# A change to a kernel

A Trainium2 kernel in raw Bass. Each change is traced through the code before it is run; then its result is given, and at the end why.

## The inputs

The reference program's inputs, by name, type and shape:

~~~text
L0_attn_x: float32 [4, 512, 256]
L0_attn_B: float32 [128, 256]
L0_attn_C: float32 [256, 128]
L0_attn_D: float32 [256]
L0_ffn_gate_w: float32 [8, 256]
L0_ffn_w1: float32 [8, 512, 256]
L0_ffn_w2: float32 [8, 256, 512]
L0_ffn_w3: float32 [8, 512, 256]
L0_c: float32 [4, 256]
L0_wmod: float32 [256, 1536]
~~~

## The kernel

This version passes the check below. Parts that the changes do not touch are left out, as marked.

~~~python
from contextlib import ExitStack
import concourse.bass as bass
from concourse import mybir
P = 128
BATCH, SEQ, D, NSTATE = 4, 512, 256, 128
E, I, TOPK = 8, 512, 2
TOKENS = BATCH * SEQ
TILES = TOKENS // P
PB = SEQ // P
KD = D // P
KI = I // P
SLOT_TILES = TOKENS * TOPK // P + E - 1
ALWAYS = TOKENS * TOPK // P + E // 2
W3 = KD * I
W2 = 2 * W3
WSTEP = W2 + KI * D
MROW = 3 * D
PIECES = 3
GROUPS = 4
ROWS = 4
EPS = 1e-5
JITTER2 = 0.02
FAR = -3.0e38
F32 = mybir.dt.float32
BF16 = mybir.dt.bfloat16
F16 = mybir.dt.float16
I32 = mybir.dt.int32
U32 = mybir.dt.uint32
ALU = mybir.AluOpType
ACT = mybir.ActivationFunctionType
AX_X = mybir.AxisListType.X
C_ID = 0
C_UP = C_ID + P
C_IOTA = C_UP + P
C_TOK = C_IOTA + P
C_TIE = C_TOK + 2 * TILES
C_TRASH = C_TIE + E
C_BEFORE = C_TRASH + 1
C_END = C_BEFORE + E * E
def build(nc, x_in, bT_in, c_in, dT_in, gw_in, w_in, cond_in, wmod_in, const_in, out):
    ctx = ExitStack()
    with ctx:
        def sb(name, cols, dt=F32):
            return ctx.enter_context(nc.sbuf_tensor(name, [P, cols], dt))
        def sem(name):
            return ctx.enter_context(nc.semaphore(name))
        h2_dram = nc.dram_tensor("h2_gb_rows", (TOKENS, 2 * D), F32, kind="Internal").ap()
        mod_dram = nc.dram_tensor("mod_rows", (BATCH, 3 * D), F32, kind="Internal").ap()
# ... lines 49 to 53 left out
        c_nat = sb("c_nat", KD * NSTATE)
        dT = sb("dT", KD)
        gw = sb("gw", KD * E)
        cond = sb("cond", KD * BATCH)
        cond_silu = sb("cond_silu", KD * BATCH)
        WC = KD * BATCH
        mod_col = sb("mod_col", 5 * WC)
        gate_tmp = sb("gate_tmp", 2 * WC)
        ga_d = sb("ga_d", WC)
        mod_row = sb("mod_row", 2 * MROW)
        row_tmp = sb("row_tmp", 2 * D)
        mod_all = sb("mod_all", BATCH * 3 * D)
        c_ga = sb("c_ga", BATCH * D)
        diag = sb("diag", BATCH * D)
        stats = sb("stats", PB * 6)
        mean_var = sb("mean_var", PB * 2)
        var_eps = sb("var_eps", PB)
        rstd = sb("rstd", PB)
        stats2 = sb("stats2", PB * 6)
        mean_var2 = sb("mean_var2", PB * 2)
        var_eps2 = sb("var_eps2", PB)
        minus_mean2 = sb("minus_mean2", PB)
        rstd2 = sb("rstd2", PB)
        shift2 = sb("shift2", PB)
        minus_half = sb("minus_half", PB)
        work = sb("work", 4 * PB * D)
        xhat = work[:, 0:PB * D]
        xhat2 = work[:, PB * D:2 * PB * D]
        hT = work[:, 2 * PB * D:3 * PB * D]
        h2T = work[:, 3 * PB * D:4 * PB * D]
        c_scaled = xhat2
        stateT = sb("stateT", SEQ)
        h2 = sb("h2", PB * D)
        R = PB * E
        TE = TILES * E
        NP = TOPK * TILES
        logit = sb("logit", 2 * TE)
        logit_abs = sb("logit_abs", TE)
        top = sb("top", NP)
        tie = sb("tie", TE)
        tie_max = sb("tie_max", TILES)
        pick = sb("pick", 2 * TE)
        below = sb("below", 2 * TE)
        scale = sb("scale", TE)
        keep = sb("keep", 2 * TE)
        expo = sb("expo", 2 * TE)
        expo_sum = sb("expo_sum", NP)
        gate = sb("gate", NP)
        both = sb("both", TE, BF16)
        upper_b = sb("upper_b", P, BF16)
        ones_b = sb("ones_b", P, BF16)
        slot_of = sb("slot_of", TE)
        slot_pick = sb("slot_pick", 2 * TE)
        slot = sb("slot", NP)
        slot_i = sb("slot_i", NP, I32)
        lo_i = sb("lo_i", NP, I32)
        hi_i = sb("hi_i", NP, I32)
        lo_h = sb("lo_h", NP, F16)
        lo_hot = sb("lo_hot", NP * P, F16)
        cnt_i = sb("cnt_i", E, I32)
        tiles_i = sb("tiles_i", E, I32)
        tiles_of = sb("tiles_of", E)
        tiles_before = sb("tiles_before", E * E)
        first_slot = sb("first_slot", E)
        end_tile = sb("end_tile", E)
        hi_h = sb("hi_h", NP, F16)
        gate_hi = sb("gate_hi", NP, F16)
        gate_lo = sb("gate_lo", NP, F16)
        gate_rest = sb("gate_rest", NP)
        iota_h = sb("iota_h", P, F16)
        past = sb("past", SLOT_TILES * E)
        expert_f = sb("expert_f", SLOT_TILES)
# ... lines 126 to 128 left out
        warm_in = sb("warm_in", 512, BF16)
        HV = 3 * SLOT_TILES
        hi_hot = sb("hi_hot", NP * SLOT_TILES, F16)
        hi_val = wmod[:, :].bitcast(F16)[:, 0:NP * HV]
        slot_tab = sb("slot_tab", HV)
        slot_gate = sb("slot_gate", SLOT_TILES)
# ... lines 135 to 138 left out
        to_now = sb("to_now", 1, U32)
        rows = [work[:, 2 * n * D:2 * (n + 1) * D] for n in range(ROWS)]
        rest = work[:, 2 * ROWS * D:]
        rowsT = rest[:, 0:KD * P]
        y_gated = rest[:, KD * P:KD * P + D]
        silu = rest[:, 2 * D:2 * D + I]
        act_ = rest[:, 2 * D + I:2 * D + 2 * I]
        actT = rest[:, 2 * D + 2 * I:2 * D + 2 * I + KI * P]
        ident = const[:, C_ID:C_ID + P]
        bank = [ctx.enter_context(nc.psum_tensor(f"bank{n}", [P, 512], F32)) for n in range(8)]
        xhatT_ps = bank[0:2]
# ... lines 150 to 186 left out
        col_b_ready = sem("mod_cols_b_psum_ready")
        modcol_done = sem("mod_cols_done")
        ga_d_ready = sem("ga_times_D_ready")
        c_scaled_ready = sem("c_scaled_ready")
# ... lines 191 to 200 left out
        hT_ready = sem("hT_ready")
        state_ps_ready = sem("state_psum_ready")
        state_ready = sem("state_ready")
        attn_ready = sem("attn_psum_ready")
        x1_ready = sem("x1_ready")
        xhat2_ready = sem("xhat2_ready")
        h2_scaled = sem("h2_scaled")
        h2_ready = sem("h2_ready")
        h2T_ps_ready = sem("h2T_psum_ready")
        h2T_ready = sem("h2T_ready")
        logits_ready = sem("logits_psum_ready")
        logits_out = sem("logits_copied")
        h2_stored = sem("h2_rows_stored")
        gb_stored = sem("gb_rows_stored")
        x1_stored = sem("x1_stored_to_output")
        both_ready = sem("both_choices_ready")
        dve_done = sem("vector_step_done")
        below_ready = sem("distances_ready")
        expo_ready = sem("exponentials_ready")
        rank_ready = sem("ranks_psum_ready")
        count_ready = sem("expert_totals_ready")
        lo_hot_ready = sem("slot_in_tile_one_hots_ready")
        tok_vals_ready = sem("token_values_ready")
        table_ps_ready = sem("slot_table_psum_ready")
        from_ready = sem("rows_to_fetch_ready")
# ... lines 226 to 242 left out
        UNROLL = 4
        LAST = ALWAYS - 1
        HEAD = 2 + (LAST - 2) % UNROLL
        assert UNROLL == ROWS and (LAST - HEAD) % UNROLL == 0
        MORE = range(ALWAYS, SLOT_TILES)
        def slots_used(engine):
            return engine.value_load(tiles_used[0:1, 0:1], min_val=0, max_val=SLOT_TILES)
        @block.sync
        def _(sp):
            def x_rows(ap, b, n):
                return ap[b * SEQ:(b + n) * SEQ, :].rearrange("(j p) d -> p j d", p=P)
            def tiles(t, b, n):
                return t[:, b * PB * D:(b + n) * PB * D].rearrange("p (j d) -> p j d", d=D)
            def load_piece(n):
                part = WSTEP // PIECES
                sp.dma_start(w[:, bass.ds(n * part, part)], w_in[:, bass.ds(n * part, part)]).then_inc(w_loaded, 16)
            half = KD * MROW
            sp.dma_start(cond[:, :], cond_in).then_inc(cond_loaded, 16)
            sp.dma_start(tiles(x, 0, 1), x_rows(x_in, 0, 1)).then_inc(x_first_loaded, 16)
            sp.dma_start(wmod[:, 0:half], wmod_in[:, 0:half]).then_inc(wmod_a_loaded, 16)
            sp.dma_start(const[:, :], const_in).then_inc(const_loaded, 16)
            sp.dma_start(c_nat[:, :], c_in).then_inc(small_loaded, 16)
            sp.dma_start(bT[:, :], bT_in).then_inc(small_loaded, 16)
            sp.dma_start(dT[:, :], dT_in).then_inc(small_loaded, 16)
            sp.dma_start(gw[:, :], gw_in).then_inc(small_loaded, 16)
            sp.dma_start(wmod[:, half:2 * half], wmod_in[:, half:2 * half]).then_inc(wmod_b_loaded, 16)
            sp.dma_start(tiles(x, 1, 1), x_rows(x_in, 1, 1)).then_inc(x_second_loaded, 16)
            sp.dma_start(tiles(x, 2, 2), x_rows(x_in, 2, 2)).then_inc(x_rest_loaded, 16)
            sp.wait_ge(modrow_done, 1)
            sp.dma_start(mod_dram, mod_row[0:BATCH, MROW:2 * MROW]).then_inc(mod_stored, 16)
            sp.wait_ge(mod_stored, 16)
            sp.dma_start(mod_all[:, :], mod_dram.rearrange("(a b) c -> a (b c)", a=1).to_broadcast((P, BATCH * MROW)))\
                .then_inc(mod_spread, 16)
            sp.wait_ge(mod_spread, 16)
            with sp.Fori(0, BATCH) as b:
                sp.dma_start(h2_dram[bass.ds(b * SEQ, SEQ), D:2 * D].rearrange("(j p) d -> p j d", p=P),
                             mod_all[:, bass.ds(b * MROW + 2 * D, D)].unsqueeze(1).to_broadcast((P, PB, D)))\
                    .then_inc(gb_stored, 16)
            load_piece(0)
            with sp.Fori(0, BATCH) as b:
                sp.wait_ge(x1_ready, 2 * b + 2)
                sp.dma_start(out[bass.ds(b * SEQ, SEQ), :].rearrange("(j p) d -> p j d", p=P),
                             x[:, bass.ds(b * (PB * D), PB * D)].rearrange("p (j d) -> p j d", d=D))\
                    .then_inc(x1_stored, 16)
                sp.wait_ge(h2_ready, b + 1)
                sp.dma_start(h2_dram[bass.ds(b * SEQ, SEQ), 0:D].rearrange("(j p) d -> p j d", p=P),
                             h2[:, :].rearrange("p (j d) -> p j d", d=D)).then_inc(h2_stored, 16)
            with sp.Fori(1, PIECES * E) as n:
                sp.wait_ge(w_loaded, 16 * n)
                load_piece(n)
        NG = NP // GROUPS
        CHOICE_PARTS = ((0, TILES - PB), (TILES - PB, TILES))
        def by_tile(ap, g):
            return ap[:, g * NG:(g + 1) * NG].unsqueeze(2).to_broadcast((P, NG, SLOT_TILES))
        def tile_hots(g):
            return hi_hot[:, g * NG * SLOT_TILES:(g + 1) * NG * SLOT_TILES].rearrange("p (n s) -> p n s", s=SLOT_TILES)
        def tile_values(g, m):
            vals = hi_val[:, g * NG * HV:(g + 1) * NG * HV].rearrange("p (n v) -> p n v", v=HV)
            return vals[:, :, m * SLOT_TILES:(m + 1) * SLOT_TILES]
        @block.gpsimd
        def _(pool):
            pool.memset(warm_in[:, :], 1.0).then_inc(warm_set, 1)
            pool.memset(minus_half[:, :], -0.5).then_inc(consts_set, 1)
            pool.memset(ones_b[:, :], 1.0).then_inc(consts_set, 1)
            pool.wait_ge(consts_set, 2)
            def power1(b):
                pool.wait_ge(var_ready, b + 1)
                pool.tensor_tensor(rstd[:, :], var_eps[:, :], minus_half[:, :], ALU.pow).then_inc(rstd_ready, 1)
            def power2(b):
                pool.wait_ge(var2_ready, b + 1)
                pool.tensor_tensor(rstd2[:, :], var_eps2[:, :], minus_half[:, :], ALU.pow).then_inc(rstd2_ready, 1)
                pool.wait_ge(rstd2_ready, b + 1)
                pool.tensor_tensor(shift2[:, :], minus_mean2[:, :], rstd2[:, :], ALU.mult).then_inc(shift2_ready, 1)
            def row(b, m):
                return mod_all[:, b * MROW + m * D:b * MROW + (m + 1) * D].unsqueeze(1).to_broadcast((P, PB, D))
            h2_tiles = h2[:, :].rearrange("p (j d) -> p j d", d=D)
            def scale_h2(b):
                pool.wait_ge(xhat2_ready, PB * (b + 1))
                if b:
                    pool.wait_ge(h2_stored, 16 * b)
                pool.tensor_tensor(h2_tiles, xhat2.rearrange("p (j d) -> p j d", d=D), row(b, 1), ALU.mult)\
                    .then_inc(h2_scaled, 1)
            def shift_h2(b):
                pool.wait_ge(h2_scaled, b + 1)
                pool.tensor_tensor(h2_tiles, h2_tiles, row(b, 0), ALU.add).then_inc(h2_ready, 1)
            power1(0)
            power1(1)
            power1(2)
            power2(0)
            pool.wait_ge(mod_spread, 16)
            for b in range(1, BATCH):
                if b + 2 < BATCH:
                    power1(b + 2)
                scale_h2(b - 1)
                power2(b)
                shift_h2(b - 1)
            scale_h2(BATCH - 1)
            shift_h2(BATCH - 1)
            for g in range(GROUPS):
                pool.wait_ge(hots_ready, g + 1)
                for m, val in enumerate((gate_hi, gate_lo)):
                    pool.tensor_tensor(tile_values(g, m + 1), tile_hots(g), by_tile(val, g), ALU.mult)\
                        .then_inc(gate_vals_ready, 1)
            copies = pool.alloc_register("index_copies")
            def copy_index(now, table, s, count):
                pool.tensor_copy(now, table[:, bass.ds(s, 1)]).then_inc(idx_ready, 1)
                if count is None:
                    pool.reg_add(copies, copies, 1)
                    count = copies
                pool.wait_ge(gb_stored, 16 * BATCH)
                pool.wait_ge(idx_ready, count)
            def fetch(s, h, count=None):
                copy_index(from_now[:, h:h + 1], row_from, s, count)
                pool.indirect_dma_start(rows[h], None, h2_dram,
                                        bass.IndirectOffsetOnAxis(ap=from_now[:, h:h + 1], axis=0))\
                    .then_inc(rows_loaded[h], 16)
            def add_back(s, count=None):
                pool.wait_ge(y_gated_ready, s + 1)
                copy_index(to_now[:, :], row_to, s, count)
                pool.indirect_dma_start(out, bass.IndirectOffsetOnAxis(ap=to_now[:, :], axis=0), y_gated,
                                        None, compute_op=ALU.add).then_inc(y_added, 16)
            pool.wait_ge(from_ready, 1)
            pool.wait_ge(h2_stored, 16 * BATCH)
            pool.wait_ge(x1_stored, 16 * BATCH)
            fetch(0, 0, 1)
            fetch(1, 1, 2)
            fetch(2, 2, 3)
            pool.wait_ge(table_ready, 1)
            done = 3
            for s in range(1, HEAD):
                fetch(s + 2, (s + 2) % ROWS, done + 1)
                if s >= 2:
                    pool.wait_ge(y_added, 16 * (s - 1))
                add_back(s - 1, done + 2)
                done += 2
            pool.reg_mov(copies, done)
            with pool.Fori(0, (LAST - HEAD) // UNROLL - 1) as r:
                s0 = r * UNROLL + HEAD
                for u in range(UNROLL):
# ... lines 382 to 386 left out
            def finish(s_now, last, copies_made):
                for s in range(s_now, last + 2):
                    if s + 2 <= last and last == LAST:
                        fetch(s + 2, (s + 2) % ROWS, copies_made + 1)
                        copies_made += 1
                    pool.wait_ge(y_added, 16 * (s - 1))
                    add_back(s - 1, copies_made + 1)
                    copies_made += 1
                pool.wait_ge(y_added, 16 * (last + 1))
                return copies_made
            used = slots_used(pool)
            done = finish(s0, LAST, done)
            with pool.If(used > ALWAYS):
                for s in MORE:
                    fetch(s, s % ROWS, done + 1)
# ... lines 402 to 404 left out
        def _(act):
            act.wait_ge(cond_loaded, 16)
            act.activation(cond_silu[:, :], cond[:, :], ACT.Silu).then_inc(cond_done, 1)
            def modulate(b):
                for k in range(KD):
                    act.wait_ge(xhatT_ready, KD * b + k + 1)
                    act.activation(hT[:, k * SEQ:(k + 1) * SEQ], xhatT_ps[k][:, :], ACT.Identity,
                                   bias=mod_col[:, k * BATCH + b:k * BATCH + b + 1],
                                   scale=mod_col[:, WC + k * BATCH + b:WC + k * BATCH + b + 1]).then_inc(hT_ready, 1)
            def state(b):
                act.wait_ge(state_ps_ready, b + 1)
                act.activation(stateT[:, :], state_ps[:, :], ACT.Tanh).then_inc(state_ready, 1)
            def normalize2(b):
                act.wait_ge(shift2_ready, b + 1)
                for q in range(PB):
                    act.activation(xhat2[:, q * D:(q + 1) * D], x[:, (b * PB + q) * D:(b * PB + q + 1) * D], ACT.Identity,
                                   bias=shift2[:, q:q + 1], scale=rstd2[:, q:q + 1]).then_inc(xhat2_ready, 1)
            def modulate2(b):
                for k in range(KD):
                    act.wait_ge(h2T_ps_ready, b + 1)
                    act.activation(h2T[:, k * SEQ:(k + 1) * SEQ], h2T_ps[k][:, :], ACT.Identity,
                                   bias=mod_col[:, 3 * WC + k * BATCH + b:3 * WC + k * BATCH + b + 1],
                                   scale=mod_col[:, 4 * WC + k * BATCH + b:4 * WC + k * BATCH + b + 1]).then_inc(h2T_ready, 1)
            act.wait_ge(row_a_ready, 1)
            act.activation(mod_row[0:BATCH, 2 * D:3 * D], row_a_ps[1][0:BATCH, 0:D], ACT.Copy).then_inc(row_a_done, 1)
            act.wait_ge(modcol_done, 1)
            modulate(0)
            def diagonals(b):
                for k in range(KD):
                    last = act.activation(diag[:, b * D + k * P:b * D + (k + 1) * P], ident, ACT.Copy,
                                          scale=ga_d[:, k * BATCH + b:k * BATCH + b + 1])
                last.then_inc(diag_ready, 1)
            def copy_c_ga(n):
                act.wait_ge(c_ga_ps_ready, n + 1)
                act.activation(c_ga[:, n * 512:(n + 1) * 512], c_ga_ps[n][:, :], ACT.Copy).then_inc(c_ga_ready, 1)
            act.wait_ge(const_loaded, 16)
            act.wait_ge(ga_d_ready, 1)
# ... lines 442 to 446 left out
                diagonals(b)
            for b in range(BATCH):
                if b + 1 < BATCH:
                    act.wait_ge(attn_ready, 2 * (b + 1))
                    modulate(b + 1)
                    state(b + 1)
                if b == 1:
                    act.wait_ge(modcol_done, 2)
                if b >= 2:
                    act.wait_ge(logits_ready, b - 1)
                if b >= 1:
                    modulate2(b - 1)
                    act.wait_ge(h2_scaled, b)
                normalize2(b)
            act.wait_ge(logits_ready, BATCH - 1)
            modulate2(BATCH - 1)
            for n, (j0, j1) in enumerate(CHOICE_PARTS):
                for c in range(TOPK):
                    cols = slice(c * TE + j0 * E, c * TE + j1 * E)
                    act.wait_ge(below_ready, TOPK * n + c + 1)
                    act.activation(expo[:, cols], below[:, cols], ACT.Exp, scale=-1.0).then_inc(expo_ready, 1)
            for g in range(GROUPS):
                act.wait_ge(hots_ready, g + 1)
                for n in range(NG):
                    act.activation(tile_values(g, 0)[:, n, :], tile_hots(g)[:, n, :], ACT.Copy,
                                   scale=const[:, C_TOK + g * NG + n:C_TOK + g * NG + n + 1]).then_inc(tok_vals_ready, 1)
            act.activation(cond_silu[:, :], cond[:, :], ACT.Silu)
            def copy_rowsT(s):
                act.wait_ge(rowsT_ps_ready, s + 1)
                act.activation(rowsT, rowsT_ps[:, 0:KD * P], ACT.Copy).then_inc(rowsT_ready, 1)
# ... lines 477 to 479 left out
            def tile(s, more=True):
                act.wait_ge(up1_ready, s + 1)
                act.activation(silu, up1_ps[:, :], ACT.Silu).then_inc(silu_ready, 1)
                if more:
                    copy_rowsT(s + 1)
                act.wait_ge(actT_ps_ready, s + 1)
                act.activation(actT, actT_ps[:, :], ACT.Copy).then_inc(actT_ready, 1)
            for s in range(HEAD):
                tile(s)
            with act.Fori(0, (LAST - HEAD) // UNROLL) as r:
                s0 = r * UNROLL + HEAD
                for u in range(UNROLL):
                    tile(s0 + u)
            tile(LAST, False)
            with act.If(used > ALWAYS):
                copy_rowsT(ALWAYS)
                for s in MORE:
                    tile(s, s + 1 < SLOT_TILES)
        @block.tensor
        def _(pe):
            def transpose_xhat(b):
                pe.wait_ge(xhat_ready, b + 1)
                for k in range(KD):
                    for q in range(PB):
                        last = pe.transpose(xhatT_ps[k][:, q * P:(q + 1) * P],
                                            xhat[:, q * D + k * P:q * D + (k + 1) * P], ident)
                    last.then_inc(xhatT_ready, 1)
            def mod_rows(ps, half):
                for n, (col, width) in enumerate(((0, 512), (512, 256))):
                    for k in range(KD):
                        c0 = (half * KD + k) * MROW + col
                        last = pe.matmul(ps[n][0:BATCH, 0:width], cond_silu[:, k * BATCH:(k + 1) * BATCH],
                                         wmod[:, c0:c0 + width], start=(k == 0), stop=(k == KD - 1))
                return last
            def mod_columns(ps, ms):
                for n, m in enumerate(ms):
                    for c in range(KD):
                        last = pe.matmul(ps[:, n * WC + c * BATCH:n * WC + (c + 1) * BATCH],
                                         mod_row[0:BATCH, m * D + c * P:m * D + (c + 1) * P], ident[0:BATCH, 0:BATCH],
                                         start=True, stop=True)
                return last
            def keep_warm(n):
                for _ in range(n):
                    pe.matmul(warm_ps[:, :], warm_in[:, 0:P], warm_in[:, :], start=True, stop=True)
            def state_in(b):
                for k in range(KD):
                    pe.wait_ge(hT_ready, KD * b + k + 1)
                    last = pe.matmul(state_ps[:, :], bT[:, k * NSTATE:(k + 1) * NSTATE], hT[:, k * SEQ:(k + 1) * SEQ],
                                     start=(k == 0), stop=(k == KD - 1))
                last.then_inc(state_ps_ready, 1)
            def attn(b):
                pe.wait_ge(diag_ready, b + 1)
                pe.wait_ge(c_ga_ready, b // 2 + 1)
                pe.wait_ge(state_ready, b + 1)
                for q in range(PB):
                    o = attn_ps[q // 2]
                    c0 = (q % 2) * D
                    pe.matmul(o[:, c0:c0 + D], stateT[:, q * P:(q + 1) * P], c_ga[:, b * D:(b + 1) * D],
                              start=True, stop=False)
                    for k in range(KD):
                        last = pe.matmul(o[:, c0 + k * P:c0 + (k + 1) * P], hT[:, k * SEQ + q * P:k * SEQ + (q + 1) * P],
                                         diag[:, b * D + k * P:b * D + (k + 1) * P], start=False, stop=(k == KD - 1))
                    if q % 2:
                        last.then_inc(attn_ready, 1)
            def transpose_xhat2(b):
                for q in range(PB):
                    pe.wait_ge(xhat2_ready, PB * b + q + 1)
                    for k in range(KD):
                        last = pe.transpose(h2T_ps[k][:, q * P:(q + 1) * P],
                                            xhat2[:, q * D + k * P:q * D + (k + 1) * P], ident)
                last.then_inc(h2T_ps_ready, 1)
            def logits(b):
                pe.wait_ge(h2T_ready, KD * (b + 1))
                for q in range(PB):
                    for k in range(KD):
                        last = pe.matmul(logit_ps[:, q * E:(q + 1) * E],
                                         h2T[:, k * SEQ + q * P:k * SEQ + (q + 1) * P], gw[:, k * E:(k + 1) * E],
                                         start=(k == 0), stop=(k == KD - 1))
                last.then_inc(logits_ready, 1)
            pe.wait_ge(warm_set, 1)
            keep_warm(14)
            pe.wait_ge(cond_done, 1)
            pe.wait_ge(wmod_a_loaded, 16)
# ... lines 563 to 569 left out
            def transpose_c(n):
                pe.wait_ge(hT_ready, n + 1)
                pe.wait_ge(c_scaled_ready, n + 1)
                for i in range(4):
                    last = pe.transpose(c_ga_ps[n][:, i * P:(i + 1) * P], c_scaled[:, (4 * n + i) * P:(4 * n + i + 1) * P],
                                        ident)
                last.then_inc(c_ga_ps_ready, 1)
            transpose_c(0)
            pe.wait_ge(small_loaded, 64)
            state_in(0)
            transpose_c(1)
            for b in range(BATCH):
                if b >= 1:
                    if b + 1 < BATCH:
                        transpose_xhat(b + 1)
                    pe.wait_ge(x1_ready, 2 * b)
                attn(b)
                if b == 0:
                    pe.wait_ge(c_ga_ready, 2)
                    transpose_xhat(1)
                    pe.wait_ge(row_b_done, 2)
                    pe.wait_ge(modcol_done, 1)
                    mod_columns(col_b_ps, (3, 4)).then_inc(col_b_ready, 1)
                if b >= 3:
                    pe.wait_ge(logits_out, b - 2)
                if b == 2:
                    pe.wait_ge(modcol_done, 2)
                if b >= 2:
                    logits(b - 2)
                if b >= 1:
                    transpose_xhat2(b - 1)
                if b + 1 < BATCH:
                    state_in(b + 1)
            pe.wait_ge(logits_out, BATCH - 2)
            keep_warm(6)
            logits(BATCH - 2)
            keep_warm(6)
            transpose_xhat2(BATCH - 1)
            keep_warm(6)
            pe.wait_ge(logits_out, BATCH - 1)
            logits(BATCH - 1)
            keep_warm(10)
            pe.wait_ge(both_ready, 2)
            for j in range(TILES):
                last = pe.matmul(count_ps, ones_b[:, :], both[:, j * E:(j + 1) * E],
                                 start=(j == 0), stop=(j == TILES - 1))
            last.then_inc(count_ready, 1)
            pe.matmul(rank_ps, upper_b[:, :], both[:, :], start=True, stop=False)
            for d in range(1, TILES):
                last = pe.matmul(rank_ps[:, d * E:TE], ones_b[:, :], both[:, 0:TE - d * E],
                                 start=False, stop=(d == TILES - 1))
            last.then_inc(rank_ready, 1)
            keep_warm(28)
            for g in range(GROUPS):
                pe.wait_ge(lo_hot_ready, g + 1)
                pe.wait_ge(tok_vals_ready, NG * (g + 1))
                pe.wait_ge(gate_vals_ready, 2 * (g + 1))
                for n in range(g * NG, (g + 1) * NG):
                    last = pe.matmul(tab_ps[:, 0:HV], lo_hot[:, n * P:(n + 1) * P], hi_val[:, n * HV:(n + 1) * HV],
                                     start=(n == 0), stop=(n == NP - 1))
                if g == GROUPS - 2:
                    keep_warm(3)
            last.then_inc(table_ps_ready, 1)
            keep_warm(22)
            def transpose_rows(s, h, count):
                pe.wait_ge(rows_loaded[h], count)
                for k in range(KD):
                    last = pe.transpose(rowsT_ps[:, k * P:(k + 1) * P], rows[h][:, k * P:(k + 1) * P], ident)
                last.then_inc(rowsT_ps_ready, 1)
            def weights_needed(s):
                return pe.value_load(load_need[0:1, bass.ds(s, 1)], min_val=16 * PIECES, max_val=16 * PIECES * E)
            def up(s, off, need):
                pe.wait_ge(rowsT_ready, s + 1)
                pe.wait_ge(w_loaded, need)
                for m, ps, done in ((0, up1_ps, up1_ready), (W3, up3_ps, up3_ready)):
                    for k in range(KD):
                        last = pe.matmul(ps[:, :], rowsT[:, k * P:(k + 1) * P], w[:, bass.ds(off + m + k * I, I)],
                                         start=(k == 0), stop=(k == KD - 1))
                    last.then_inc(done, 1)
            def down(s, off):
                pe.wait_ge(actT_ready, s + 1)
                for k in range(KI):
                    last = pe.matmul(y_ps[:, 0:D], actT[:, k * P:(k + 1) * P], w[:, bass.ds(off + W2 + k * D, D)],
                                     start=(k == 0), stop=(k == KI - 1))
                last.then_inc(y_ready, 1)
            def transpose_act(s):
                pe.wait_ge(act_ready, s + 1)
                for k in range(KI):
                    last = pe.transpose(actT_ps[:, k * P:(k + 1) * P], act_[:, k * P:(k + 1) * P], ident)
                last.then_inc(actT_ps_ready, 1)
            def weight_column(s):
                return pe.value_load(expert_off[0:1, bass.ds(s, 1)], min_val=0, max_val=(E - 1) * WSTEP)
            pe.wait_ge(table_ready, 1)
            transpose_rows(0, 0, 16)
            up(0, weight_column(0), weights_needed(0))
            def step(s, h, count, off, with_down=True):
                off = off + [weight_column(s + 1)]
                need = weights_needed(s + 1)
                transpose_rows(s + 1, h, count)
                if with_down:
                    down(s - 1, off[0])
                transpose_act(s)
                up(s + 1, off[2], need)
                return off[1:]
            off = [None, weight_column(0)]
            off = step(0, 1, 16, off, False)
            for s in range(1, HEAD):
                if s >= 2:
                    pe.wait_ge(y_gated_ready, s - 1)
                off = step(s, (s + 1) % ROWS, 16 * ((s + 1) // ROWS + 1), off)
            with pe.Fori(0, (LAST - HEAD) // UNROLL) as r:
                s0 = r * UNROLL + HEAD
                off = [weight_column(s0 - 1), weight_column(s0)]
# ... lines 683 to 686 left out
            def finish(last):
                pe.wait_ge(y_gated_ready, last - 1)
                down(last - 1, weight_column(last - 1))
                transpose_act(last)
                pe.wait_ge(y_gated_ready, last)
                down(last, weight_column(last))
            used = slots_used(pe)
            finish(LAST)
            with pe.If(used > ALWAYS):
                transpose_rows(ALWAYS, ALWAYS % ROWS, 16 * (ALWAYS // ROWS + 1))
                up(ALWAYS, weight_column(ALWAYS), weights_needed(ALWAYS))
# ... lines 698 to 703 left out
        def _(dve):
            steps = [0]
            def link(ins):
                ins.then_inc(dve_done, 1)
                steps[0] += 1
                dve.wait_ge(dve_done, steps[0])
            def x_tile(b, q):
                return x[:, (b * PB + q) * D:(b * PB + q + 1) * D]
            def moments(st, mv):
                for q in range(PB):
                    last = dve.bn_aggr(mv[:, q * 2:(q + 1) * 2], st[:, q * 6:(q + 1) * 6])
                link(last)
            def statistics(b):
                for q in range(PB):
                    last = dve.bn_stats(stats[:, q * 6:(q + 1) * 6], x_tile(b, q))
                link(last)
                moments(stats, mean_var)
                dve.tensor_scalar(var_eps[:, :], mean_var[:, 1:2 * PB:2], EPS, None, ALU.add).then_inc(var_ready, 1)
            def normalize(b):
                dve.wait_ge(rstd_ready, b + 1)
                if b:
                    dve.wait_ge(xhatT_ready, KD * b)
                for q in range(PB):
                    last = dve.tensor_scalar(xhat[:, q * D:(q + 1) * D], x_tile(b, q),
                                             mean_var[:, 2 * q:2 * q + 1], rstd[:, q:q + 1],
                                             ALU.subtract, ALU.mult)
                last.then_inc(xhat_ready, 1)
            def residual(b):
                for g in range(2):
                    dve.wait_ge(attn_ready, 2 * b + g + 1)
                    xs = x[:, (b * PB + 2 * g) * D:(b * PB + 2 * g + 2) * D]
                    dve.tensor_tensor(xs, attn_ps[g][:, :], xs, ALU.add).then_inc(x1_ready, 1)
                    dve.wait_ge(x1_ready, 2 * b + g + 1)
                    for q in (2 * g, 2 * g + 1):
                        last = dve.bn_stats(stats2[:, q * 6:(q + 1) * 6], x_tile(b, q))
# ... lines 739 to 742 left out
                dve.tensor_scalar(minus_mean2[:, :], mean_var2[:, 0:2 * PB:2], -1.0, None, ALU.mult)
                dve.tensor_scalar(var_eps2[:, :], mean_var2[:, 1:2 * PB:2], EPS, None, ALU.add).then_inc(var2_ready, 1)
            def copy_logits(b):
                dve.wait_ge(logits_ready, b + 1)
                dve.tensor_copy(logit[:, b * R:(b + 1) * R], logit_ps).then_inc(logits_out, 1)
            def clamp_gate(out_, in_, t_sign, t_abs):
                dve.tensor_scalar(t_sign, in_, 0.0, 2.0, ALU.is_ge, ALU.mult)
                link(dve.scalar_tensor_tensor(t_abs, in_, -1.0, in_, ALU.mult, ALU.max))
                link(dve.tensor_scalar(t_abs, t_abs, 0.25, None, ALU.max))
                return dve.scalar_tensor_tensor(out_, t_sign, -1.0, t_abs, ALU.add, ALU.mult)
# ... lines 753 to 762 left out
            dve.wait_ge(col_a_ready, 1)
            dve.tensor_copy(mod_col[:, 0:3 * WC], col_a_ps[:, 0:3 * WC]).then_inc(modcol_done, 1)
            dve.wait_ge(modcol_done, 1)
            ga = mod_col[:, 2 * WC:3 * WC]
            link(clamp_gate(ga, ga, gate_tmp[:, 0:WC], gate_tmp[:, WC:2 * WC]))
            dve.wait_ge(small_loaded, 64)
            dve.tensor_tensor(ga_d[:, :].rearrange("p (k b) -> p k b", b=BATCH),
                              ga.rearrange("p (k b) -> p k b", b=BATCH),
                              dT[:, :].unsqueeze(2).to_broadcast((P, KD, BATCH)), ALU.mult).then_inc(ga_d_ready, 1)
            for b in range(BATCH):
                for k in range(KD):
# ... lines 774 to 793 left out
            dve.wait_ge(col_b_ready, 1)
            dve.tensor_copy(mod_col[:, 3 * WC:5 * WC], col_b_ps[:, 0:2 * WC]).then_inc(modcol_done, 1)
            for b in range(1, BATCH):
                if b + 1 < BATCH:
# ... lines 798 to 803 left out
            def je(ap):
                return ap.rearrange("p (j e) -> p j e", e=E)
            def part(t, c, j0, j1, width=E):
                return t[:, (c * TILES + j0) * width:(c * TILES + j1) * width]
# ... lines 808 to 826 left out
            def thresholds(j0, j1, n_before):
                n = j1 - j0
                for c in range(TOPK):
                    tops = part(top, c, j0, j1, 1).unsqueeze(2).to_broadcast((P, n, E))
                    far, scales = je(part(below, c, j0, j1)), je(part(scale, 0, j0, j1))
                    dve.tensor_tensor(far, tops, je(part(logit, c, j0, j1)), ALU.subtract).then_inc(below_ready, 1)
                    link(dve.tensor_tensor(scales, je(part(logit_abs, 0, j0, j1)), tops, ALU.max))
                    dve.wait_ge(below_ready, n_before + c + 1)
                    link(dve.scalar_tensor_tensor(je(part(keep, c, j0, j1)), scales, JITTER2, far,
                                                  ALU.mult, ALU.is_ge))
            copy_logits(BATCH - 2)
            dve.wait_ge(logits_out, BATCH - 1)
            choose(*CHOICE_PARTS[0])
            thresholds(*CHOICE_PARTS[0], 0)
            copy_logits(BATCH - 1)
            dve.wait_ge(logits_out, BATCH)
            choose(*CHOICE_PARTS[1])
            thresholds(*CHOICE_PARTS[1], TOPK)
# ... lines 845 to 888 left out
            dve.wait_ge(table_ps_ready, 1)
            dve.tensor_scalar(row_from[:, :], tab_ps[:, 0:SLOT_TILES], -1.0, 0.0, ALU.add, ALU.max).then_inc(from_ready, 1)
            link(dve.tensor_copy(slot_tab[:, :], tab_ps[:, 0:HV]))
            token1 = slot_tab[:, 0:SLOT_TILES]
# ... lines 893 to 897 left out
            def gate_up(s):
                dve.wait_ge(silu_ready, s + 1)
                dve.wait_ge(up3_ready, s + 1)
                dve.tensor_tensor(act_, silu, up3_ps[:, :], ALU.mult).then_inc(act_ready, 1)
            def gate_y(s, h, wait_added=True):
                dve.wait_ge(y_ready, s + 1)
                if wait_added:
                    dve.wait_ge(y_added, 16 * s)
                dve.scalar_tensor_tensor(y_gated, y_ps[:, 0:D], slot_gate[:, bass.ds(s, 1)], rows[h][:, D:2 * D],
                                         ALU.mult, ALU.mult).then_inc(y_gated_ready, 1)
            used = slots_used(dve)
            gate_up(0)
# ... lines 910 to 928 left out
def kernel(**inputs):
# ... lines 930 to 932 left out
    def rows_by_chunk(a):
        c = a.shape[0] // P
        return np.ascontiguousarray(a.reshape(c, P, -1).transpose(1, 0, 2).reshape(P, -1))
    def experts(a):
        t = a.transpose(0, 2, 1)
        e, n, m = t.shape
        return t.reshape(e, n // P, P, m).transpose(2, 0, 1, 3).reshape(P, e, -1)
# ... lines 940 to 944 left out
    const[:, C_TOK:C_TOK + 2 * TILES] = 1 + np.arange(P)[:, None] + P * np.tile(np.arange(TILES), 2)
# ... lines 946 to 960 left out
    aps = [nc.dram_tensor(n, a.shape, F32, kind="ExternalInput").ap() for n, a in feeds.items()]
    out = nc.dram_tensor("out", (TOKENS + P, D), F32, kind="ExternalOutput").ap()
# ... lines 963 to 966 left out
~~~

## The check

Each version is built for the chip and then run in the instruction-level simulator with its race detector on. The run must end, and the outputs must be finite and agree with the reference within bounds. A version can fail by a data race, a semaphore race, a deadlock, NaN or inf, wrong values, a read of memory that it has not written, or a refusal by the build. The simulator fills memory that was never written with NaN and refuses most reads of bytes that still belong to an earlier tile. The race detector takes semaphore waits and drains, with what follows from them, as order. Queue order serves between TensorE's matmuls and transposes, except in the row-tile case below; on another engine it does not order a compute instruction's write after an earlier compute instruction's read, whatever the distance. It also counts as data races, when nothing orders them, two engines on one PSUM bank and 32-partition quadrant, reads included; two matmuls from different row tiles of one tiling mode into one bank and quadrant; and two Pool instructions in which different Q7 cores both read or both write the same 16 partitions, the cores being counted from each operand's start partition. A wait on an engine's compute instruction covers its earlier compute instructions. Most reads of SBUF or PSUM bytes last written under another tensor's name are refused, padding included.

## Change 1, to the kernel above

~~~diff
--- before.py
+++ after.py
@@ -63,8 +63,9 @@
         mod_row = sb("mod_row", 2 * MROW)
         row_tmp = sb("row_tmp", 2 * D)
         mod_all = sb("mod_all", BATCH * 3 * D)
-        c_ga = sb("c_ga", BATCH * D)
-        diag = sb("diag", BATCH * D)
+        attn_w = sb("attn_w", 2 * BATCH * D)
+        c_ga = attn_w[:, 0:BATCH * D]
+        diag = attn_w[:, BATCH * D:]
         stats = sb("stats", PB * 6)
         mean_var = sb("mean_var", PB * 2)
         var_eps = sb("var_eps", PB)
@@ -78,12 +79,12 @@
         minus_half = sb("minus_half", PB)
         work = sb("work", 4 * PB * D)
         xhat = work[:, 0:PB * D]
-        xhat2 = work[:, PB * D:2 * PB * D]
+        xhat2 = [work[:, PB * D:2 * PB * D], sb("xhat2_odd", PB * D)]
         hT = work[:, 2 * PB * D:3 * PB * D]
         h2T = work[:, 3 * PB * D:4 * PB * D]
-        c_scaled = xhat2
+        c_scaled = xhat2[0]
         stateT = sb("stateT", SEQ)
-        h2 = sb("h2", PB * D)
+        h2 = sb("h2", 2 * PB * D)
         R = PB * E
         TE = TILES * E
         NP = TOPK * TILES
@@ -109,7 +110,7 @@
         lo_i = sb("lo_i", NP, I32)
         hi_i = sb("hi_i", NP, I32)
         lo_h = sb("lo_h", NP, F16)
-        lo_hot = sb("lo_hot", NP * P, F16)
+        lo_hot = attn_w[:, :].bitcast(F16)[:, 0:NP * P]
         cnt_i = sb("cnt_i", E, I32)
         tiles_i = sb("tiles_i", E, I32)
         tiles_of = sb("tiles_of", E)
@@ -210,7 +211,7 @@
         h2T_ready = sem("h2T_ready")
         logits_ready = sem("logits_psum_ready")
         logits_out = sem("logits_copied")
-        h2_stored = sem("h2_rows_stored")
+        h2_stored = [sem("h2_rows_stored_even"), sem("h2_rows_stored_odd")]
         gb_stored = sem("gb_rows_stored")
         x1_stored = sem("x1_stored_to_output")
         both_ready = sem("both_choices_ready")
@@ -279,14 +280,17 @@
                              mod_all[:, bass.ds(b * MROW + 2 * D, D)].unsqueeze(1).to_broadcast((P, PB, D)))\
                     .then_inc(gb_stored, 16)
             load_piece(0)
-            with sp.Fori(0, BATCH) as b:
-                sp.wait_ge(x1_ready, 2 * b + 2)
-                sp.dma_start(out[bass.ds(b * SEQ, SEQ), :].rearrange("(j p) d -> p j d", p=P),
-                             x[:, bass.ds(b * (PB * D), PB * D)].rearrange("p (j d) -> p j d", d=D))\
-                    .then_inc(x1_stored, 16)
-                sp.wait_ge(h2_ready, b + 1)
-                sp.dma_start(h2_dram[bass.ds(b * SEQ, SEQ), 0:D].rearrange("(j p) d -> p j d", p=P),
-                             h2[:, :].rearrange("p (j d) -> p j d", d=D)).then_inc(h2_stored, 16)
+            with sp.Fori(0, BATCH // 2) as pair:
+                for odd in range(2):
+                    b = pair * 2 + odd
+                    sp.wait_ge(x1_ready, 2 * b + 2)
+                    sp.dma_start(out[bass.ds(b * SEQ, SEQ), :].rearrange("(j p) d -> p j d", p=P),
+                                 x[:, bass.ds(b * (PB * D), PB * D)].rearrange("p (j d) -> p j d", d=D))\
+                        .then_inc(x1_stored, 16)
+                    sp.wait_ge(h2_ready, b + 1)
+                    sp.dma_start(h2_dram[bass.ds(b * SEQ, SEQ), 0:D].rearrange("(j p) d -> p j d", p=P),
+                                 h2[:, odd * PB * D:(odd + 1) * PB * D].rearrange("p (j d) -> p j d", d=D))\
+                        .then_inc(h2_stored[odd], 16)
             with sp.Fori(1, PIECES * E) as n:
                 sp.wait_ge(w_loaded, 16 * n)
                 load_piece(n)
@@ -310,34 +314,40 @@
                 pool.tensor_tensor(rstd[:, :], var_eps[:, :], minus_half[:, :], ALU.pow).then_inc(rstd_ready, 1)
             def power2(b):
                 pool.wait_ge(var2_ready, b + 1)
+                if b:
+                    pool.wait_ge(xhat2_ready, PB * b)
                 pool.tensor_tensor(rstd2[:, :], var_eps2[:, :], minus_half[:, :], ALU.pow).then_inc(rstd2_ready, 1)
                 pool.wait_ge(rstd2_ready, b + 1)
                 pool.tensor_tensor(shift2[:, :], minus_mean2[:, :], rstd2[:, :], ALU.mult).then_inc(shift2_ready, 1)
             def row(b, m):
                 return mod_all[:, b * MROW + m * D:b * MROW + (m + 1) * D].unsqueeze(1).to_broadcast((P, PB, D))
-            h2_tiles = h2[:, :].rearrange("p (j d) -> p j d", d=D)
+            def h2_tiles(b):
+                return h2[:, (b % 2) * PB * D:(b % 2 + 1) * PB * D].rearrange("p (j d) -> p j d", d=D)
             def scale_h2(b):
                 pool.wait_ge(xhat2_ready, PB * (b + 1))
-                if b:
-                    pool.wait_ge(h2_stored, 16 * b)
-                pool.tensor_tensor(h2_tiles, xhat2.rearrange("p (j d) -> p j d", d=D), row(b, 1), ALU.mult)\
+                if b >= 2:
+                    pool.wait_ge(h2_stored[b % 2], 16 * (b // 2))
+                pool.tensor_tensor(h2_tiles(b), xhat2[b % 2].rearrange("p (j d) -> p j d", d=D), row(b, 1), ALU.mult)\
                     .then_inc(h2_scaled, 1)
             def shift_h2(b):
                 pool.wait_ge(h2_scaled, b + 1)
-                pool.tensor_tensor(h2_tiles, h2_tiles, row(b, 0), ALU.add).then_inc(h2_ready, 1)
+                pool.tensor_tensor(h2_tiles(b), h2_tiles(b), row(b, 0), ALU.add).then_inc(h2_ready, 1)
             power1(0)
             power1(1)
             power1(2)
             power2(0)
+            power1(3)
             pool.wait_ge(mod_spread, 16)
-            for b in range(1, BATCH):
-                if b + 2 < BATCH:
-                    power1(b + 2)
-                scale_h2(b - 1)
-                power2(b)
-                shift_h2(b - 1)
-            scale_h2(BATCH - 1)
-            shift_h2(BATCH - 1)
+            scale_h2(0)
+            power2(1)
+            shift_h2(0)
+            scale_h2(1)
+            power2(2)
+            shift_h2(1)
+            power2(3)
+            for b in (2, 3):
+                scale_h2(b)
+                shift_h2(b)
             for g in range(GROUPS):
                 pool.wait_ge(hots_ready, g + 1)
                 for m, val in enumerate((gate_hi, gate_lo)):
@@ -362,7 +372,8 @@
                 pool.indirect_dma_start(out, bass.IndirectOffsetOnAxis(ap=to_now[:, :], axis=0), y_gated,
                                         None, compute_op=ALU.add).then_inc(y_added, 16)
             pool.wait_ge(from_ready, 1)
-            pool.wait_ge(h2_stored, 16 * BATCH)
+            for odd in range(2):
+                pool.wait_ge(h2_stored[odd], 16 * BATCH // 2)
             pool.wait_ge(x1_stored, 16 * BATCH)
             fetch(0, 0, 1)
             fetch(1, 1, 2)
@@ -416,8 +427,11 @@
                 act.activation(stateT[:, :], state_ps[:, :], ACT.Tanh).then_inc(state_ready, 1)
             def normalize2(b):
                 act.wait_ge(shift2_ready, b + 1)
+                if b >= 2:
+                    act.wait_ge(h2_scaled, b - 1)
+                    act.wait_ge(h2T_ps_ready, b - 1)
                 for q in range(PB):
-                    act.activation(xhat2[:, q * D:(q + 1) * D], x[:, (b * PB + q) * D:(b * PB + q + 1) * D], ACT.Identity,
+                    act.activation(xhat2[b % 2][:, q * D:(q + 1) * D], x[:, (b * PB + q) * D:(b * PB + q + 1) * D], ACT.Identity,
                                    bias=shift2[:, q:q + 1], scale=rstd2[:, q:q + 1]).then_inc(xhat2_ready, 1)
             def modulate2(b):
                 for k in range(KD):
@@ -456,7 +470,6 @@
                     act.wait_ge(logits_ready, b - 1)
                 if b >= 1:
                     modulate2(b - 1)
-                    act.wait_ge(h2_scaled, b)
                 normalize2(b)
             act.wait_ge(logits_ready, BATCH - 1)
             modulate2(BATCH - 1)
@@ -546,7 +559,7 @@
                     pe.wait_ge(xhat2_ready, PB * b + q + 1)
                     for k in range(KD):
                         last = pe.transpose(h2T_ps[k][:, q * P:(q + 1) * P],
-                                            xhat2[:, q * D + k * P:q * D + (k + 1) * P], ident)
+                                            xhat2[b % 2][:, q * D + k * P:q * D + (k + 1) * P], ident)
                 last.then_inc(h2T_ps_ready, 1)
             def logits(b):
                 pe.wait_ge(h2T_ready, KD * (b + 1))
@@ -579,9 +592,9 @@
             state_in(0)
             transpose_c(1)
             for b in range(BATCH):
+                if b >= 2 and b + 1 < BATCH:
+                    transpose_xhat(b + 1)
                 if b >= 1:
-                    if b + 1 < BATCH:
-                        transpose_xhat(b + 1)
                     pe.wait_ge(x1_ready, 2 * b)
                 attn(b)
                 if b == 0:
@@ -590,22 +603,25 @@
                     pe.wait_ge(row_b_done, 2)
                     pe.wait_ge(modcol_done, 1)
                     mod_columns(col_b_ps, (3, 4)).then_inc(col_b_ready, 1)
-                if b >= 3:
-                    pe.wait_ge(logits_out, b - 2)
-                if b == 2:
-                    pe.wait_ge(modcol_done, 2)
+                if b == 1:
+                    transpose_xhat(2)
                 if b >= 2:
-                    logits(b - 2)
+                    pe.wait_ge(h2T_ready, KD * (b - 1))
                 if b >= 1:
                     transpose_xhat2(b - 1)
                 if b + 1 < BATCH:
                     state_in(b + 1)
+                if b == 2:
+                    pe.wait_ge(modcol_done, 2)
+                if b >= 3:
+                    pe.wait_ge(logits_out, b - 2)
+                if b >= 2:
+                    logits(b - 2)
             pe.wait_ge(logits_out, BATCH - 2)
-            keep_warm(6)
             logits(BATCH - 2)
             keep_warm(6)
             transpose_xhat2(BATCH - 1)
-            keep_warm(6)
+            keep_warm(4)
             pe.wait_ge(logits_out, BATCH - 1)
             logits(BATCH - 1)
             keep_warm(10)
~~~

### Trace

1. The diff, in order.
 - `c_ga` and `diag` become halves of one tensor `attn_w` (2048 fp32 columns).
 - `xhat2` becomes a list: the old slice of `work`, and a new `xhat2_odd`. `c_scaled` is entry 0, and `h2` doubles.
 - `lo_hot` becomes an fp16 view of `attn_w`.
 - `h2_stored` becomes two semaphores.
 - The SP store loop runs over pairs.
 - Pool: `power2` gains an `xhat2_ready` wait, `h2_tiles` alternates, and the loop is unrolled in a new order.
 - Pool's wait before the fetches covers both store semaphores.
 - ACT: `normalize2` gains waits at b >= 2, and the loop's `h2_scaled` wait goes.
 - PE: `transpose_xhat(2)` moves behind `attn(1)`, `logits(b-2)` moves behind `state_in(b+1)`, an `h2T_ready` wait appears, and warm-up counts change.

2. Space and legality. PB*D is 1024 fp32, so `xhat2_odd` adds 4 KiB per partition and `h2` 4 KiB. The separate `lo_hot` was 32*128 fp16, which is 8 KiB, and it goes. The net is 0. The view needs 4096 fp16, and `attn_w` holds 2048*2 = 4096, so it fits exactly. A bitcast slice already serves in `hi_val`, and slicing a slice already serves in `xhat`. The new operands are fp32 SBUF for ACT, Pool and PE, and PE reads fp16 from SBUF.

3. Does `lo_hot` overwrite live `c_ga` or `diag`? Their last reader is `attn(3)`, whose last matmuls raise `attn_ready` to 8. `residual(3)` on DVE waits `attn_ready, 2 * b + g + 1` = 8 at g=1. ACT's writes come earlier: `attn(3)` waits `diag_ready` 4 and `c_ga_ready` 2. The lines writing `lo_hot` are left out. They depend on the slots, which come from `both` after `copy_logits(3)`. `logits(3)` follows `attn(3)` on PE, so whichever engine writes the one-hots inherits this order. PE reads them behind `lo_hot_ready`. All names belong to one tensor, so no foreign name is read.

4. Reuse of `xhat2`. `normalize2(2)` writes entry 0 again. Its readers for b=0 are Pool `scale_h2(0)` and PE `transpose_xhat2(0)`. ACT waits `h2_scaled, b - 1` = 1 and `h2T_ps_ready, b - 1` = 1, which names both. `normalize2(3)` waits 2 and 2 for entry 1. `normalize2(1)` meets a fresh tensor. Entry 0 against `c_scaled` is the old aliasing at the old place, and `transpose_c(1)` has the same position on PE. ACT's copies of its PSUM result are partly left out; nothing there changes.

5. Does `power2(b)` overwrite `rstd2` and `shift2` too early? Its new wait is `xhat2_ready, PB * b`. For `power2(3)`, now ahead of `scale_h2(2)`, that is 12, so all four activations of `normalize2(2)` are done. Pool's own earlier read of `rstd2` is covered as well, since `normalize2` waited `shift2_ready`. For `minus_mean2` and `var_eps2` the lines before their rewrite in `residual` are left out. Pool's reads of one batch still come in batch order, published by `shift2_ready`.

6. `h2` and its stores. `scale_h2(0)` and `scale_h2(1)` write halves 0 and 1 with no predecessor. `scale_h2(2)` waits `h2_stored[0]` >= 16 and `scale_h2(3)` waits `h2_stored[1]` >= 16. The SP pairs give b = 0,1 then 2,3, waiting x1_ready 2,4,6,8 and h2_ready 1,2,3,4. Could two stores share a semaphore in flight, the hazard that the Trainium skill's DMA page describes? Store 2 needs `h2_ready` 3, after `scale_h2(2)` saw 16, so store 0 had fully landed. Stores 1 and 3 behave alike. The fetch waits 32 on each, the full count. That closes it.

7. `power1(3)` now stands before the `mod_spread` wait. It needs `var_ready` 4; before, it stood just behind that wait and ahead of `scale_h2(0)`, so nothing of Pool that used to precede it is lost. `mod_spread` comes from SP after `modrow_done`, which gives no order on `rstd` that `var_ready` lacks if `statistics(3)` follows `normalize(2)`. The DVE sequence is partly left out, but its program order with `power1(3)` is unchanged.

8. PE against ACT, run by hand for a cycle.
 - b=1: `attn(1)` gives attn_ready 4. `transpose_xhat(2)` needs xhat_ready 3. `transpose_xhat2(0)` needs xhat2_ready 4 from ACT's b=0. `state_in(2)` needs hT_ready 6; ACT's b=1 gives it after attn_ready 4 and xhatT_ready 6.
 - b=2: `transpose_xhat(3)`, then `attn(2)`, then h2T_ready 2 from `modulate2(0)` in ACT's b=1. `transpose_xhat2(1)` needs xhat2_ready 8, from `normalize2(1)` and `power2(1)`. `state_in(3)` needs `modulate(3)`, at the head of ACT's b=2 and before ACT's wait on `logits_ready` 1. Only then comes `logits(0)`, which frees ACT for `modulate2(1)`.
 - b=3: `attn(3)`, then h2T_ready 4 from `modulate2(1)`. `transpose_xhat2(2)` needs xhat2_ready 12, which needs `power2(2)`, ahead of `power2(3)` on Pool. Then `logits(1)` gives logits_ready 2.
 No cycle shows.

9. Could `power2(3)` block Pool for ever? It needs `residual(3)`, hence `attn(3)`, hence state_ready 4 and x1_ready 6. None needs `scale_h2(2)`. `normalize2(3)` needs h2_scaled 2, given earlier by `scale_h2(1)`. If DVE copies `logits(1)` before `residual(3)`, that needs `normalize2(2)`, whose own waits need `power2(2)`, h2_scaled 1 and h2T_ps_ready 1. Either order of that left-out pair completes.

10. PSUM and `h2T`. `transpose_xhat2(1)` overwrites `h2T_ps` after h2T_ready 2, and `transpose_xhat2(2)` after 4. `transpose_xhat2(3)` follows `logits(2)`, which waits 6. `modulate2(1)` overwrites `h2T` behind logits_ready 1, and `modulate2(2)` behind 2. `logits(1)` waits logits_out 1, `logits(2)` 2, `logits(3)` 3. `modcol_done` 2 still precedes `logits(0)`. `state_in(3)` now precedes that wait, but `attn(2)` waited x1_ready 4, from `residual(1)`; the column copy stands before the loop that starts at b=1. `transpose_xhat(2)` follows `state_in(1)`, whose hT_ready 4 covers ACT's reads of `xhatT_ps`. The bank table is partly left out; the removed warm-up matmuls carried no increments.

11. Row buffers in `work`. `rows` covers `xhat` and `xhat2[0]`. The last readers of entry 0 are `scale_h2(2)` and `transpose_xhat2(2)`. The first is published through the store waited at 32, the second precedes `logits(3)` and the table. The fetch waits `from_ready` and both stores. Closed.

12. Weighing. No fault follows from the printed lines. The riskiest new access is `normalize2(2)` writing `xhat2[0]`, closed by `act.wait_ge(h2_scaled, b - 1)` with `act.wait_ge(h2T_ps_ready, b - 1)`. Next is the `lo_hot` overlay, closed by `residual(3)`'s wait on `attn_ready`. The remaining doubt is the left-out DVE order and bank table. The forecast is a pass.

Verdict before the run: it passes the check (chance of passing: 86 in 100).

### Result

The version passed the check.

## Why change 1 passed

A near version was refused by the build:

~~~text
AssertionError: ran out of SBUF while allocating tensor warm_in (dt.bfloat16[128, 512]); need 1024B, have 636B (base=228708, top=229344)
  line 977, in kernel: build(nc, *aps, out)
  line 129, in build: warm_in = sb("warm_in", 512, BF16)
  line 44, in sb: return ctx.enter_context(nc.sbuf_tensor(name, [P, cols], dt))
~~~

From that version to this one:

~~~diff
--- before.py
+++ after.py
@@ -64,6 +64,7 @@
         row_tmp = sb("row_tmp", 2 * D)
         mod_all = sb("mod_all", BATCH * 3 * D)
-        c_ga = sb("c_ga", BATCH * D)
-        diag = sb("diag", BATCH * D)
+        attn_w = sb("attn_w", 2 * BATCH * D)
+        c_ga = attn_w[:, 0:BATCH * D]
+        diag = attn_w[:, BATCH * D:]
         stats = sb("stats", PB * 6)
         mean_var = sb("mean_var", PB * 2)
@@ -110,5 +111,5 @@
         hi_i = sb("hi_i", NP, I32)
         lo_h = sb("lo_h", NP, F16)
-        lo_hot = sb("lo_hot", NP * P, F16)
+        lo_hot = attn_w[:, :].bitcast(F16)[:, 0:NP * P]
         cnt_i = sb("cnt_i", E, I32)
         tiles_i = sb("tiles_i", E, I32)
@@ -211,5 +212,5 @@
         logits_ready = sem("logits_psum_ready")
         logits_out = sem("logits_copied")
-        h2_stored = sem("h2_rows_stored")
+        h2_stored = [sem("h2_rows_stored_even"), sem("h2_rows_stored_odd")]
         gb_stored = sem("gb_rows_stored")
         x1_stored = sem("x1_stored_to_output")
@@ -290,5 +291,5 @@
                     sp.dma_start(h2_dram[bass.ds(b * SEQ, SEQ), 0:D].rearrange("(j p) d -> p j d", p=P),
                                  h2[:, odd * PB * D:(odd + 1) * PB * D].rearrange("p (j d) -> p j d", d=D))\
-                        .then_inc(h2_stored, 16)
+                        .then_inc(h2_stored[odd], 16)
             with sp.Fori(1, PIECES * E) as n:
                 sp.wait_ge(w_loaded, 16 * n)
@@ -326,5 +327,5 @@
                 pool.wait_ge(xhat2_ready, PB * (b + 1))
                 if b >= 2:
-                    pool.wait_ge(h2_stored, 16 * (b - 1))
+                    pool.wait_ge(h2_stored[b % 2], 16 * (b // 2))
                 pool.tensor_tensor(h2_tiles(b), xhat2[b % 2].rearrange("p (j d) -> p j d", d=D), row(b, 1), ALU.mult)\
                     .then_inc(h2_scaled, 1)
@@ -372,5 +373,6 @@
                                         None, compute_op=ALU.add).then_inc(y_added, 16)
             pool.wait_ge(from_ready, 1)
-            pool.wait_ge(h2_stored, 16 * BATCH)
+            for odd in range(2):
+                pool.wait_ge(h2_stored[odd], 16 * BATCH // 2)
             pool.wait_ge(x1_stored, 16 * BATCH)
             fetch(0, 0, 1)
~~~

The easiest place to break was SBUF space. `h2` doubles and `xhat2_odd` is new, each adding PB*D = 1024 fp32 columns, 4096 bytes per partition, 8192 in all. The near version kept `c_ga`, `diag` and `lo_hot` as separate tensors of 4096, 4096 and 8192 bytes, and the build stopped at `warm_in`: it needs 1024 bytes and 636 are left (229344 - 228708).

The line that keeps this version right is `lo_hot = attn_w[:, :].bitcast(F16)[:, 0:NP * P]`. It lays 32*128 = 4096 fp16 values, 8192 bytes, over `attn_w`, whose 2048 fp32 columns are exactly 8192 bytes. The separate `lo_hot` goes, so the change's net growth is 0 over a kernel that fitted. The rule is the message's: a tensor that does not fit is refused.

The overlay is sound only if `c_ga` and `diag` are dead. Their last reader is `attn(3)`; `residual(3)` waits `attn_ready` 8 at its second group, and `logits(3)` follows `attn(3)` on PE. The lines that write `lo_hot` are left out, so the last link rests on the passing run.

The near version also differs in keeping one `h2_stored` semaphore. The build stopped before that could matter: not run.

On a chip. No chip run of this version is shown, and a pass in the simulator leaves that open.

The trace in hindsight. Step 2 decided it: it nets the 8 KiB growth against the removed 8 KiB `lo_hot`, which is what the near version lacked. Step 12 ranks the `normalize2(2)` write first and the overlay second and does not list space; the near version's message shows space was the tight place. The pass settles for the simulator the doubts on the unseen DVE order and bank table. Steps 3, 5, 7, 9 and 10 rested partly on left-out lines: the writer of `lo_hot`, the lines before the rewrite of `minus_mean2`, the DVE sequence and the bank table.

To carry over. When a change double-buffers SBUF tensors in a kernel that is nearly full, net the added bytes against the removed ones, and for a tensor laid over another check that it fits and that the old contents' last reader comes before the new writer.
